# A change to a kernel

A Trainium2 kernel in raw Bass. Each change is traced through the code before it is run; then its result is given, and at the end why.

## The inputs

From the reference program:

~~~python
kernel_name = 'mk_seq_preln_d1_jaxref_r8_dae108'
_drawn_inputs = setup_inputs
def setup_inputs(seed: int=0):
    np.random.seed(seed)
    _w = jnp.asarray
    def _L0_attn_setup():
        import jax, jax.numpy as jnp
        import numpy as np
        HIDDEN = 512
        HEADS = 32
        D_K = HIDDEN // HEADS
        key = jax.random.key(seed)
        ks = jax.random.split(key, 5)
        scale = 1.0 / np.sqrt(HIDDEN)
        x = jax.random.normal(ks[0], (2, 256, HIDDEN), dtype=jnp.float32)
        w_q = jax.random.uniform(ks[1], (HIDDEN, HIDDEN), jnp.float32, -scale, scale)
        w_k = jax.random.uniform(ks[2], (HIDDEN, HIDDEN), jnp.float32, -scale, scale)
        w_v = jax.random.uniform(ks[3], (HIDDEN, HIDDEN), jnp.float32, -scale, scale)
        w_o = jax.random.uniform(ks[4], (HIDDEN, HIDDEN), jnp.float32, -scale, scale)
        return {'x': x, 'w_q': w_q, 'w_k': w_k, 'w_v': w_v, 'w_o': w_o}
    _L0_attn_in = _L0_attn_setup()
    def _L0_ffn_setup():
        import jax, jax.numpy as jnp
        import numpy as np
        H, F, E, K = (512, 800, 8, 2)
        B, S = (1, 64)
        key = jax.random.key(seed)
        k0, k1, k2, k3, k4 = jax.random.split(key, 5)
        x = jax.random.normal(k0, (B, S, H), dtype=jnp.float32)
        gate_w = jax.random.normal(k1, (E, H), dtype=jnp.float32) * 0.02
        w1 = jax.random.normal(k2, (E, F, H), dtype=jnp.float32) * 0.02
        w3 = jax.random.normal(k3, (E, F, H), dtype=jnp.float32) * 0.02
        w2 = jax.random.normal(k4, (E, H, F), dtype=jnp.float32) * 0.02
        return {'x': x, 'gate_w': gate_w, 'w1': w1, 'w2': w2, 'w3': w3}
    _L0_ffn_in = _L0_ffn_setup()
    _d = {'L0_attn_x': _L0_attn_in['x'], 'L0_attn_w_q': _L0_attn_in['w_q'], 'L0_attn_w_k': _L0_attn_in['w_k'], 'L0_attn_w_v': _L0_attn_in['w_v'], 'L0_attn_w_o': _L0_attn_in['w_o'], 'L0_ffn_gate_w': _L0_ffn_in['gate_w'], 'L0_ffn_w1': _L0_ffn_in['w1'], 'L0_ffn_w2': _L0_ffn_in['w2'], 'L0_ffn_w3': _L0_ffn_in['w3']}
    _x0 = _d['L0_attn_x']
    _d['L0_attn_x'] = jax.random.normal(jax.random.fold_in(jax.random.key(seed), 1), (2, 512, 512), dtype=_x0.dtype)
    del _x0
    return _d
def setup_inputs(seed=0):
    import zlib
    import numpy as np
    out = dict(_drawn_inputs(seed))
    spreads = {}
    factors = {'L0_attn_w_q': 5.831,
     'L0_attn_w_k': 4.907,
     'L0_attn_w_v': 3.023,
     'L0_attn_w_o': 3.0,
     'L0_ffn_gate_w': 3.956,
     'L0_ffn_w1': 3.502,
     'L0_ffn_w2': 3.421,
     'L0_ffn_w3': 3.413}
    for name, (base, spread) in spreads.items():
        noise = np.random.default_rng([zlib.crc32(name.encode()), seed]).standard_normal(out[name].shape)
        drawn = base * np.exp(spread * noise) if base else spread * noise
        out[name] = jnp.asarray(drawn.astype(out[name].dtype))
    for name, factor in factors.items():
        out[name] = (out[name] * factor).astype(out[name].dtype)
    return out
~~~

## The kernel

This version passes the check below. Parts that the changes do not touch are left out, as marked.

~~~python
import concourse.bass as bass
from concourse import mybir
from contextlib import ExitStack
P = 128
B, S, HID = 2, 512, 512
NH, D = 32, 16
T = B * S
NT = T // P
TPB = S // P
HC = HID // P
E, F, TOPK = 8, 800, 2
FC = -(-F // P)
# ... lines 13 to 21 left out
SUBS = 3
CAP_0 = 2 * P
# ... lines 24 to 36 stand in the diff
LOADS = ((0, 2), (2, 4), (4, NU))
W13 = (FC - 1) * UNIT + TUNIT
PARTS = 3
EPS = 1e-5
def moe_layer(nc: bass.Bass, x, wq, wk, wv, wo, gw, w13, w2, w2t, out):
# ... lines 42 to 44 left out
    ALU, ACT, AX = mybir.AluOpType, mybir.ActivationFunctionType, mybir.AxisListType
    xn2_dram = nc.dram_tensor("xn2_rows", [1 + T, HID], f32, kind="Internal").ap()
    ctx = ExitStack()
    with ctx:
        def sem(name):
            return ctx.enter_context(nc.semaphore(name))
        def sb(c, name, shape, dt=f32):
            return c.enter_context(nc.sbuf_tensor(name, shape, dt))
# ... lines 53 to 72 left out
        dump_1 = sb(ctx, "dump_1", [P, NSUB])
# ... lines 74 to 137 left out
        second = sb(ctx, "second", [P, NT])
# ... lines 139 to 142 left out
        wtok = sb(ctx, "wtok", [P, TOPK, NT])
        pick = sb(ctx, "pick", [P, TOPK, NT, E])
        picks = sb(ctx, "picks", [P, NT, E], bf16)
        full = sb(ctx, "full", [P, E, SUBS])
        key = sb(ctx, "key", [P, E])
        above = sb(ctx, "above", [P, E, E])
# ... lines 149 to 164 stand in the diff
        ends = sb(ctx, "ends", [P, E])
        slot_e = sb(ctx, "slot_e", [P, NT, E])
        slot_p = sb(ctx, "slot_p", [P, TOPK, NT, E])
        slot_f = sb(ctx, "slot_f", [P, TOPK, NT])
        scaled_i = sb(ctx, "scaled_i", [P, TOPK, NT], i32)
        sub_i = sb(ctx, "sub_i", [P, TOPK, NT], i32)
        slot_row = sb(ctx, "slot_row", [P, TOPK, NT])
        slot_sub = sb(ctx, "slot_sub", [P, TOPK, NT])
# ... lines 173 to 191 left out
        passed = sb(ctx, "passed", [P, E, E])
        tile_f = sb(ctx, "tile_f", [P, MT])
# ... lines 194 to 253 left out
        s_xg = [sem(f"s_xg{m}") for m in range(SUBS)]
        s_xt, s_xh, s_xl = (sem(n) for n in ("s_xt", "s_xh", "s_xl"))
        s_ug, s_up, s_silu, s_act = (sem(n) for n in ("s_ug", "s_up", "s_silu", "s_act"))
        s_ah, s_al = (sem(n) for n in ("s_ah", "s_al"))
        s_down, s_yt, s_yr, s_ye = (sem(n) for n in ("s_down", "s_yt", "s_yr", "s_ye"))
        s_last = sem("s_last")
        s_add = [sem(f"s_add{m}") for m in range(SUBS)]
# ... lines 261 to 283 left out
        def job_read(eng, n):
            if jobs[n][0] in "tqk":
                eng.wait_ge(s_jd, d_count[n])
            eng.wait_ge(s_ja, a_count[n])
# ... lines 288 to 302 left out
        max_banks = [ps2[:, 0, :], ps2[:, 1, :], ps_m[:, :]]
        turn_of = {t: n for n, t in enumerate(turns)}
# ... lines 305 to 322 stand in the diff
            return u * UNIT, UNIT if u < NU - 1 else TUNIT
        y_banks = (ps_o[:, :], ps2[:, 0, :], ps2[:, 1, :])
        def rows_bank(i, m):
            return (ps_m[:, :], ps2[:, 0, :], ps2[:, 1, :])[m] if isinstance(i, int) and i == 0 else (
# ... lines 327 to 329 left out
        def max_bank_free(eng, g, what):
            n = turn_of[g, what] - 3
            if n >= 0:
                before, what = turns[n]
                if what in ("maxima", "projection", "router"):
                    eng.wait_ge({"maxima": s_mr, "projection": s_res, "router": s_t2e}[what], before + 1)
                else:
                    eng.wait_ge(s_mx, before * 16 + what + 1)
# ... lines 338 to 340 left out
        def _(sp):
            x_t = x.rearrange("(n p) h -> p n h", p=P)
            for half, done in ((0, s_x[0]), (1, s_x_more)):
                at = slice(half * TPB // 2, (half + 1) * TPB // 2)
                sp.dma_start(x_sb[:, at, :], x_t[:, at, :]).then_inc(done, 16)
# ... lines 346 to 348 left out
            for to, w, done in zip(w_raw[1:], (wk, wv), s_w[1:]):
                sp.dma_start(to, w.rearrange("p (c e) -> p c e", c=HC)).then_inc(done, 16)
# ... lines 351 to 431 left out
            def load2(e, cond):
                sp.dma_start(w2_sb[:, 0:FC - 1, :].rearrange("p c f -> p (c f)"),
                             w2[bass.ds(e, 1), :, :].rearrange("a p n -> (a p) n"), cond=cond).then_inc(s_w2, 16)
                sp.dma_start(w2_sb[0:STACK, FC - 1, :],
                             w2t[bass.ds(e, 1), :, :].broadcast_to([3, FTAIL, HID]), cond=cond).then_inc(s_w2, 16)
            def ahead(i):
                e, new = of_tile(i)
                for q, (_, u1) in enumerate(LOADS):
                    sp.wait_ge(s_lo13, NU * (i - 1) + u1)
                    load13(q, e, new)
                for h in range(3):
                    sp.wait_ge(s_lo2[h], i)
                load2(e, new)
# ... lines 445 to 447 left out
            load2(0, None)
            for b in range(B):
# ... lines 450 to 465 stand in the diff
            pool.memset(ident[:, :], 0.0).then_inc(s_zero, 1)
            pool.memset(before_b[:, :], 1.0).then_inc(s_zero, 1)
            pool.memset(rec_row[:, :], 0.0).then_inc(s_zero, 1)
            pool.wait_ge(s_zero, 3)
            pool.affine_select(out=ident[:, :], in_=ident[:, :], compare_op=ALU.not_equal, fill=1.0,
                               base=0, pattern=[[-1, P]], channel_multiplier=1).then_inc(s_const, 1)
            pool.affine_select(out=before_b[:, :], in_=before_b[:, :], compare_op=ALU.is_gt, fill=0.0,
                               base=0, pattern=[[1, P]], channel_multiplier=-1).then_inc(s_const, 1)
# ... lines 474 to 485 left out
            pool.iota(sub_of[:, :], pattern=[[1, NSUB]], base=0, channel_multiplier=0,
                      allow_small_or_imprecise_dtypes=True).then_inc(s_const, 1)
            pool.iota(full_at[:, :, :], pattern=[[0, E], [CAP_MORE, SUBS]], base=0, channel_multiplier=0,
                      allow_small_or_imprecise_dtypes=True).then_inc(s_const, 1)
            pool.iota(key_bias[:, 1:E], pattern=[[-1, E - 1]], base=E - 1, channel_multiplier=0,
                      allow_small_or_imprecise_dtypes=True).then_inc(s_const, 1)
            pool.memset(key_bias[:, 0:1], float(2 * E * T)).then_inc(s_const, 1)
            pool.memset(cap_bias[:, 1:E], float(CAP + STEP)).then_inc(s_const, 1)
            pool.memset(cap_bias[:, 0:1], float(CAP_0)).then_inc(s_const, 1)
            pool.iota(token_parts[:, 0, :, :], pattern=[[0, TOPK], [P, NT]], base=0, channel_multiplier=0,
# ... lines 496 to 504 stand in the diff
            pool.wait_ge(s_zt, 1)
            pool.affine_select(out=e_before[:, :, :], in_=e_before[:, :, :], compare_op=ALU.is_gt, fill=0.0,
                               base=0, pattern=[[1, E], [-1, E]], channel_multiplier=0).then_inc(s_const, 1)
# ... lines 508 to 513 left out
            for g in range(NG):
# ... lines 515 to 517 left out
                pool.tensor_tensor(o_norm[:, g % 2, :], o_raw[:, g % 2, :], rec_all[:, :],
                                   ALU.mult).then_inc(s_on, 1)
                if g == 10:
# ... lines 521 to 523 left out
                    for c in range(HC):
                        pool.wait_ge(s_woh, c + 1)
                        pool.tensor_tensor(wo_lo[:, c, :], wo_sb[:, c, :], wo_hi[:, c, :].bitcast(f32),
                                           ALU.subtract).then_inc(s_wol, 1)
                if g % 2 == 1 and g < NG - 1:
                    c = g // 2
                    for done in s_oc:
                        pool.wait_ge(done, 16 * (c + 1))
                    pool.tensor_copy(o_hi[:, c, :], o_all[:, c, :]).then_inc(s_oh, 1)
                    pool.wait_ge(s_oh, c + 1)
                    pool.tensor_tensor(o_lo[:, c, :], o_all[:, c, :], o_hi[:, c, :].bitcast(f32),
                                       ALU.subtract).then_inc(s_ol, 1)
            pool.wait_ge(s_pv, TPB * NG)
            pool.memset(w2_sb[:, FC - 1, :], 0.0).then_inc(s_tail, 1)
            def gather(at, i):
                for m in range(subs_of(i)):
                    rows = rows_of_sub(i, m)
                    pool.indirect_dma_start(
                        out=xg[0:rows, m, :], out_offset=None, in_=xn2_dram[:, :],
                        in_offset=bass.IndirectOffsetOnAxis(ap=at[0:rows, m:m + 1], axis=0)).then_inc(s_xg[m], 16)
            def rows_in(i, count):
                n = subs_of(i)
                pool.tensor_copy(from_now[:, 0:n], from_row[:, bass.ds(sub_at(i), n)]).then_inc(s_now, 1)
# ... lines 547 to 558 stand in the diff
                        out=out[:, :], out_offset=bass.IndirectOffsetOnAxis(ap=to_now[0:rows, m:m + 1], axis=0),
                        in_=y_sb[0:rows, m, :], in_offset=None, compute_op=ALU.add).then_inc(s_add[m], 16)
            def added(i):
                for m in range(SUBS):
                    count = landed(i, m)
                    if not (isinstance(count, int) and count == 0):
                        pool.wait_ge(s_add[m], 16 * count)
# ... lines 566 to 568 left out
            pool.tensor_tensor(carrier[:, SUBS:], dump_1[:, 0:1], dump_1[:, 0:1], ALU.add).then_inc(s_sent, 1)
            pool.wait_ge(s_where, 3)
# ... lines 571 to 591 stand in the diff
            def three(o, x_hi, x_lo, w_hi, w_lo, start, stop):
                pe.matmul(o, x_hi, w_hi, start=start, stop=False)
# ... lines 594 to 797 left out
            def slots():
                for k in range(TOPK):
                    pe.wait_ge(s_hot, k + 1)
                    for t in range(NT):
                        last = pe.matmul(ps2[:, 0, 0:NSUB], row_hot[:, k, t, :], token_of[:, k, t, :],
                                         start=(k == 0 and t == 0), stop=(k == TOPK - 1 and t == NT - 1))
                last.then_inc(s_inv, 1)
            def slot_weights():
                for k in range(TOPK):
                    pe.wait_ge(s_heavy, k + 1)
                    for t in range(NT):
                        last = pe.matmul(ps_m[:, 0:PARTS * NSUB], row_hot[:, k, t, :],
                                         weight_of[:, k, t, :, :].rearrange("p a m -> p (a m)"),
                                         start=(k == 0 and t == 0), stop=(k == TOPK - 1 and t == NT - 1))
                last.then_inc(s_invw, 1)
# ... lines 813 to 837 stand in the diff
                        pe.wait_ge(s_act, NU * i)
                    at, size = unit_at(u)
                    wide = size // (2 * HC)
                    pair = 2 * (u % 2)
                    if u < NU - 1:
                        for half, done in ((0, s_ug), (1, s_up)):
                            if u >= 2:
                                pe.wait_ge((s_silu, s_act)[half], NU * i + u - 1)
                            for c in range(HC):
                                w = slice(at + (half * HC + c) * wide, at + (half * HC + c + 1) * wide)
                                last = three(ps4[:, pair + half, 0:cap], w13_hi[:, w], w13_lo[:, w], xgT_hi[:, c, 0:cap],
                                             xgT_lo[:, c, 0:cap], c == 0, c == HC - 1)
                            last.then_inc(done, 1)
                    else:
                        pe.wait_ge(s_silu, NU * i + u - 1)
                        for c in range(HC):
                            w = slice(at + 2 * c * wide, at + 2 * (c + 1) * wide)
                            last = three(ps4[0:2 * wide, pair, 0:cap], w13_hi[:, w], w13_lo[:, w], xgT_hi[:, c, 0:cap],
                                         xgT_lo[:, c, 0:cap], c == 0, c == HC - 1)
                        last.then_inc(s_up, 1)
            def rows_out(i):
                pe.wait_ge(s_yt, HC * (i + 1))
                for m in range(subs_of(i)):
                    rows = rows_of_sub(i, m)
# ... lines 862 to 865 left out
            def down(i, h):
                first = isinstance(i, int) and i == 0
                if h >= 2:
                    pe.wait_ge(s_yt, HC * i + h - 1)
                elif not first:
                    pe.wait_ge(s_ye, subs_ahead(i - 1) + min(h + 2, subs_of(i - 1)))
                cap = cap_of(i)
                o, cols = ps2[:, h % 2, 0:cap], slice(h * P, (h + 1) * P)
                for c in range(FC):
# ... lines 875 to 878 left out
                    if c < FC - 1:
                        three(o, w2_hi[:, c, cols], w2_lo[:, c, cols], act_hi[:, c, 0:cap], act_lo[:, c, 0:cap], c == 0, False)
                    else:
                        if h == 0:
                            pe.wait_ge(s_lo2[2], i + 1)
                        pe.matmul(o, w2_hi[0:STACK, c, cols], act_hi[0:STACK, c, 0:cap],
# ... lines 885 to 891 stand in the diff
                        pe.wait_ge(s_lo2[c // (FC // 2)], i + 1)
                    if m == 0:
                        pe.wait_ge(s_al, NU * i + c + 1)
                    if c < FC - 1:
                        three(y_banks[m][0:n, :], act_hi[:, c, rows], act_lo[:, c, rows], w2_hi[:, c, :],
                              w2_lo[:, c, :], c == 0, False)
                    else:
                        if m == 0:
# ... lines 900 to 908 stand in the diff
                        down(i, h)
                else:
                    for m in range(2):
                        down_last(i, m)
# ... lines 913 to 925 stand in the diff
                a.wait_ge(s_var, n)
# ... lines 927 to 987 left out
            def split13(i, u):
                first = isinstance(i, int) and i == 0
                a.wait_ge(s_w13[min(u // 2, len(LOADS) - 1)], 16 * (i + 1))
                if not first:
                    a.wait_ge(s_up, NU * (i - 1) + u + 1)
                at = slice(unit_at(u)[0], sum(unit_at(u)))
                a.activation(w13_hi[:, at], w13_sb[:, at], ACT.Copy).then_inc(s_hi13, 1)
# ... lines 995 to 997 left out
            for done in s_oc:
                a.wait_ge(done, 16 * NG // 2)
# ... lines 1000 to 1005 left out
            split13(0, 0)
# ... lines 1007 to 1012 left out
            parts_out(1, TPB - 1)
# ... lines 1014 to 1021 stand in the diff
                first = isinstance(i, int) and i == 0
# ... lines 1023 to 1029 left out
                elif not first:
                    a.wait_ge(s_act, NU * i)
                if tail:
                    a.activation(gate[FTAIL:2 * FTAIL, u % 2, 0:cap], ps4[0:FTAIL, 2 * (u % 2), 0:cap],
                                 ACT.Silu).then_inc(s_silu, 1)
                else:
# ... lines 1036 to 1043 stand in the diff
                    at = slice(FTAIL, 2 * FTAIL)
                    a.activation(act_hi[0:FTAIL, u, 0:cap], act[at, u % 2, 0:cap], ACT.Copy)
                    a.activation(act_hi[at, u, 0:cap], act[at, u % 2, 0:cap], ACT.Copy).then_inc(s_ah, 1)
            def rows_hi(i, m):
                a.wait_ge(s_xt, subs_ahead(i) + m + 1)
                if not (isinstance(i, int) and i == 0):
                    a.wait_ge(s_up, NU * i)
                rows = rows_of_sub(i, m)
                a.activation(xgT_hi[:, :, m * P:m * P + rows],
                             rows_bank(i, m).rearrange("p (c t) -> p c t", c=HC)[:, :, 0:rows],
                             ACT.Copy).then_inc(s_xh, 1)
            def hidden_out(i, h):
                a.wait_ge(s_down, HC * i + h + 1)
                if isinstance(i, int) and i == 0:
                    a.wait_ge(s_init, 16 * (SUBS + 1))
                else:
# ... lines 1060 to 1092 stand in the diff
                        for u in ((2,), (3, 4), (5,), (6,))[h]:
                            split13(i + 1, u)
# ... lines 1095 to 1114 stand in the diff
            def link(ins):
                chain[0] += 1
                ins.then_inc(s_dve, 1)
                v.wait_ge(s_dve, chain[0])
# ... lines 1119 to 1122 left out
            def variance(t0, t1):
# ... lines 1124 to 1126 left out
                v.tensor_scalar(rstd[:, t0:t1], aggr[:, t0:t1, 1], EPS, None, ALU.add).then_inc(s_var, 1)
            def scaled(to, x, t0, t1, done):
# ... lines 1129 to 1131 left out
                for t in range(t0, t1):
                    v.tensor_scalar(to[:, t, :], x[:, t, :], aggr[:, t, 0:1], rstd[:, t:t + 1],
                                    ALU.subtract, ALU.mult).then_inc(done, 1)
            def weights(which):
                v.wait_ge(s_wh, which + 1)
                at = slice(P if which == 0 else 0, HID)
                v.tensor_tensor(w_lo[which][:, :, at], w_raw[which][:, :, at], w_hi[which][:, :, at].bitcast(f32),
                                ALU.subtract).then_inc(s_wl, 1)
# ... lines 1140 to 1152 left out
            v.tensor_tensor(w_lo[0][:, :, 0:P], w_raw[0][:, :, 0:P], w_hi[0][:, :, 0:P].bitcast(f32),
                            ALU.subtract).then_inc(s_wql, 1)
            scaled(x_sb, x_sb, 2, TPB, s_xn)
            for n, (kind, b, i) in enumerate(jobs):
# ... lines 1157 to 1164 left out
                if kind == "t":
                    v.wait_ge(s_ja, a_count[n])
                    at = slice(i * P, (i + 1) * P)
                    v.tensor_tensor(xnT_lo[:, :, at], job_bank[n].rearrange("p (c t) -> p c t", c=HC),
                                    xnT_hi[:, :, at].bitcast(f32), ALU.subtract).then_inc(s_jd, 1)
                elif kind in "qk":
                    hi, lo = (q_hi, q_lo) if kind == "q" else (k_hi, k_lo)
                    v.wait_ge(s_ja, a_count[n])
                    v.tensor_tensor(lo[:, b * HC + i, :], job_bank[n], hi[:, b * HC + i, :].bitcast(f32),
                                    ALU.subtract).then_inc(s_jd, 1)
# ... lines 1175 to 1177 left out
            def residual(t):
# ... lines 1179 to 1181 left out
                v.tensor_tensor(x1[:, t, :], o, x1[:, t, :], ALU.add).then_inc(s_res, 1)
# ... lines 1183 to 1186 left out
            for s in range(0, NG + 2):
# ... lines 1188 to 1190 left out
                for u2 in range(16):
# ... lines 1192 to 1194 left out
                    if u2 == 1 and g >= 0:
                        v.wait_ge(s_so[g % 2], 16 * (g // 2 + 1))
                        v.reciprocal(sum_rec[:, g % 2, :], sum_rec[:, g % 2, :]).then_inc(s_rc, 1)
                        if s == NG - 1:
                            residual(0)
                            v.tensor_reduce(chunk_sum[:, :], ident[:, :].rearrange("p (c k) -> p c k", c=HC)[:, :, 0:E]
                                            .rearrange("p c e -> p e c"), AX.X, ALU.max).then_inc(s_sum, 1)
# ... lines 1202 to 1217 left out
            v.tensor_tensor(o_lo[:, NG // 2 - 1, :], o_all[:, NG // 2 - 1, :], o_hi[:, NG // 2 - 1, :].bitcast(f32),
                            ALU.subtract).then_inc(s_endl, 1)
# ... lines 1220 to 1228 left out
            def split13(i, u):
                v.wait_ge(s_hi13, NU * i + u + 1)
                if not (isinstance(i, int) and i == 0):
                    v.wait_ge(s_up, NU * (i - 1) + u + 1)
                at = slice(unit_at(u)[0], sum(unit_at(u)))
                v.tensor_tensor(w13_lo[:, at], w13_sb[:, at], w13_hi[:, at].bitcast(f32),
                                ALU.subtract).then_inc(s_lo13, 1)
# ... lines 1236 to 1250 left out
            v.tensor_tensor(picks[:, :, :], pick[:, 0, :, :], pick[:, 1, :, :], ALU.add).then_inc(s_pick, 1)
            v.tensor_tensor(gap[:, :], top[:, :, 1], top[:, :, 0], ALU.subtract).then_inc(s_lsh, 1)
# ... lines 1253 to 1260 left out
            v.tensor_tensor(row_hot_0[:, :, :], row_of[:, :].unsqueeze(1).broadcast_to([P, NT, P]),
                            row_0[:, :].unsqueeze(2).broadcast_to([P, NT, P]), ALU.is_equal).then_inc(s_hot_0, 1)
            v.wait_ge(s_rank, 1)
            count_e = ps2[:, 0, 0:E]
            per_expert = lambda a: a.unsqueeze(1).broadcast_to([P, NT, E])
# ... lines 1266 to 1270 left out
            v.tensor_tensor(beyond[:, 0, :, :], ps_m[:, 0:NT * E].rearrange("p (t e) -> p t e", e=E),
                            per_expert(cap_e[:, :]), ALU.subtract)
            link(v.tensor_tensor(over[:, :], count_e, cap_e[:, :], ALU.subtract))
            v.wait_ge(s_inv_0, 1)
            v.tensor_copy(from_row_0[:, :], ps4[:, 0, 0:2]).then_inc(s_where, 1)
            link(v.tensor_tensor(full[:, :, :], over[:, :].unsqueeze(2).broadcast_to([P, E, SUBS]), full_at[:, :, :],
                                 ALU.is_gt))
            link(v.tensor_reduce(c_f[:, :], full[:, :, :], AX.X, ALU.add))
            link(v.tensor_tensor(c_bef[:, :, :], e_before[:, :, :],
# ... lines 1280 to 1293 stand in the diff
            for k in range(TOPK):
                ins = v.tensor_tensor(slot_p[:, k, :, :], pick[:, k, :, :], slot_e[:, :, :], ALU.mult)
            link(ins)
            link(v.tensor_reduce(slot_f[:, :, :], slot_p[:, :, :, :], AX.X, ALU.add))
# ... lines 1298 to 1300 left out
            v.scalar_tensor_tensor(slot_row[:, :, :], slot_sub[:, :, :], -float(P), slot_f[:, :, :], ALU.mult, ALU.add)
            def experts_of_tiles():
# ... lines 1303 to 1315 stand in the diff
                link(v.tensor_tensor(new_f[:, 1:MT], tile_f[:, 1:MT], tile_f[:, 0:MT - 1], ALU.subtract))
                v.tensor_scalar(new_i[:, :], new_f[:, :], 0.0, None, ALU.not_equal).then_inc(s_slot, 1)
            def subs_hot():
                subs = sub_of[:, :].unsqueeze(1).broadcast_to([P, NT, NSUB])
                for k in range(TOPK):
                    ins = v.tensor_tensor(sub_hot[:, k, :, :], subs,
                                          slot_sub[:, k, :].unsqueeze(2).broadcast_to([P, NT, NSUB]), ALU.is_equal)
                link(ins)
            def tokens_of(k):
                v.tensor_tensor(token_of[:, k, :, :], sub_hot[:, k, :, :],
                                tokens[:, k, :].unsqueeze(2).broadcast_to([P, NT, NSUB]), ALU.mult)
            def rows_of(k):
                v.tensor_tensor(row_hot[:, k, :, :], row_of[:, :].unsqueeze(1).broadcast_to([P, NT, P]),
                                slot_row[:, k, :].unsqueeze(2).broadcast_to([P, NT, P]), ALU.is_equal).then_inc(s_hot, 1)
            def tables():
                v.wait_ge(s_inv, 1)
                v.tensor_copy(from_row[:, :], ps2[:, 0, 0:NSUB]).then_inc(s_where, 1)
                link(v.tensor_copy(inv[:, 0, :], ps2[:, 0, 0:NSUB]))
                link(v.scalar_tensor_tensor(empty[:, :], inv[:, 0, :], 0.0, dump_1[:, :], ALU.is_equal, ALU.mult))
                v.scalar_tensor_tensor(to_row[:, :], inv[:, 0, :], -1.0, empty[:, :],
                                       ALU.add, ALU.add).then_inc(s_where, 1)
# ... lines 1337 to 1346 left out
            def weights_of(k):
                for n in range(PARTS):
                    ins = v.tensor_tensor(weight_of[:, k, :, n, :], sub_hot[:, k, :, :],
                                          parts[:, n, k, :].unsqueeze(2).broadcast_to([P, NT, NSUB]), ALU.mult)
                ins.then_inc(s_heavy, 1)
            def weights_in():
                v.wait_ge(s_invw, 1)
                link(v.tensor_copy(weight_parts[:, :, :].rearrange("p a m -> p (a m)"), ps_m[:, 0:PARTS * NSUB]))
                link(v.tensor_tensor(inv[:, 1, :], weight_parts[:, 0, :], weight_parts[:, 1, :], ALU.add))
# ... lines 1356 to 1363 stand in the diff
                if h:
                    at = slice(FTAIL, 2 * FTAIL)
                    v.tensor_tensor(w2_hi[at, FC - 1, :], w2_sb[at, FC - 1, :], w2_hi[at, FC - 1, :].bitcast(f32),
                                    ALU.subtract).then_inc(s_lo2[2], 1)
            def rows_lo(i, m):
                v.wait_ge(s_xh, subs_ahead(i) + m + 1)
                if not (isinstance(i, int) and i == 0):
                    v.wait_ge(s_up, NU * i)
                rows = rows_of_sub(i, m)
                at = slice(m * P, m * P + rows)
                v.tensor_tensor(xgT_lo[:, :, at], rows_bank(i, m).rearrange("p (c t) -> p c t", c=HC)[:, :, 0:rows],
                                xgT_hi[:, :, at].bitcast(f32), ALU.subtract).then_inc(s_xl, 1)
            def gated(i, u, cap):
# ... lines 1377 to 1380 left out
                elif not (isinstance(i, int) and i == 0):
                    v.wait_ge(s_al, NU * i)
                pair = 2 * (u % 2)
                if u < NU - 1:
                    v.tensor_tensor(act[:, u % 2, 0:cap], gate[:, u % 2, 0:cap], ps4[:, pair + 1, 0:cap],
                                    ALU.mult).then_inc(s_act, 1)
                else:
                    at = slice(FTAIL, 2 * FTAIL)
                    v.tensor_tensor(act[at, u % 2, 0:cap], gate[at, u % 2, 0:cap], ps4[at, pair, 0:cap],
# ... lines 1390 to 1397 stand in the diff
                else:
# ... lines 1399 to 1418 stand in the diff
                        weights_of(0)
                    if second and u == 1:
                        weights_of(1)
                    if second and u == 2:
                        weights_in()
                    if u in (3, 4):
                        split2(i, u - 3)
# ... lines 1426 to 1432 stand in the diff
                        for u in ((0, 1), (2, 3), (4, 5, 6))[m]:
# ... lines 1434 to 1451 stand in the diff
    import concourse.bacc as bacc
    from concourse.bass_utils import run_bass_kernel_spmd
# ... lines 1454 to 1484 left out
~~~

## The check

Each version is built for the chip and then run in the instruction-level simulator with its race detector on. The run must end, and the outputs must be finite and agree with the reference within bounds. A version can fail by a data race, a semaphore race, a deadlock, NaN or inf, wrong values, a read of memory that it has not written, or a refusal by the build. The simulator fills memory that was never written with NaN and refuses most reads of bytes that still belong to an earlier tile.

## Change 1, to the kernel above

~~~diff
--- before.py
+++ after.py
@@ -24,13 +24,13 @@
 CAP = 302
 STEP = 12
 CAP_MORE = 2 * P
-CAPS = [CAP_0] + [CAP - STEP * n for n in range(E - 2)]
-CAP_LAST = CAP - STEP * (E - 2)
+CAPS = [CAP_0] + [CAP - STEP * n for n in range(E - 1)]
 EXTRA = 7
 MT = E + EXTRA
 THIRDS = sum(c > 2 * P for c in CAPS)
-LAST_AT = SUBS * (E - 2) + 2
-NSUB = LAST_AT + 2 * (EXTRA + 1)
+LAST = E - 1
+MORE_AT = SUBS * LAST + 2
+NSUB = MORE_AT + 2 * EXTRA
 UNIT = 2 * HC * P
 TUNIT = 2 * HC * FTAIL
 NU = FC
@@ -149,16 +149,11 @@
         place = sb(ctx, "place", [P, E])
         cap_e = sb(ctx, "cap_e", [P, E])
         over = sb(ctx, "over", [P, E])
-        shift_1 = sb(ctx, "shift_1", [P, 1])
-        shift_e = sb(ctx, "shift_e", [P, E])
-        base_e = sb(ctx, "base_e", [P, 2, E])
+        base_e = sb(ctx, "base_e", [P, E])
         over_at = sb(ctx, "over_at", [P, E])
         jump = sb(ctx, "jump", [P, E])
         beyond = sb(ctx, "beyond", [P, 2, NT, E])
         owner = sb(ctx, "owner", [P, 2, E, E])
-        late = sb(ctx, "late", [P, E])
-        rest_1 = sb(ctx, "rest_1", [P, 1])
-        rest = sb(ctx, "rest", [P, E])
         c_f = sb(ctx, "c_f", [P, E])
         c_bef = sb(ctx, "c_bef", [P, E, E])
         first = sb(ctx, "first", [P, E])
@@ -305,18 +300,23 @@
         def tiles_taken(eng):
             eng.wait_ge(s_slot, 1)
             return eng.value_load(more_i[0:1, 0:1], min_val=0, max_val=EXTRA) + E
-        def cap_of(i, last=False):
-            return CAP_LAST if last else CAPS[i] if isinstance(i, int) and i < E - 1 else CAP_MORE
+        def cap_of(i):
+            return CAPS[i] if isinstance(i, int) else CAP_MORE
         def subs_of(i):
             return -(-cap_of(i) // P)
-        def rows_of_sub(i, m, last=False):
-            return min(P, cap_of(i, last) - m * P)
+        def rows_of_sub(i, m):
+            return min(P, cap_of(i) - m * P)
         def thirds(i):
-            return sum(subs_of(n) == SUBS for n in range(i)) if isinstance(i, int) and i < E else THIRDS
+            return sum(subs_of(n) == SUBS for n in range(i)) if isinstance(i, int) else THIRDS
         def subs_ahead(i):
             return 2 * i + thirds(i)
         def sub_at(i):
-            return SUBS * i if isinstance(i, int) and i < E - 1 else 2 * (i - (E - 1)) + LAST_AT
+            return SUBS * i if isinstance(i, int) else 2 * (i - E) + MORE_AT
+        def downs_done(eng, i):
+            if not isinstance(i, int):
+                eng.wait_ge(s_last, 2 * (i - LAST))
+            elif i:
+                eng.wait_ge(s_down, HC * i)
         def landed(i, m):
             return i if m < 2 else thirds(i)
         def unit_at(u):
@@ -450,16 +450,16 @@
                 sp.wait_ge(s_xn2, TPB * (b + 1))
                 sp.dma_start(xn2_dram[1:1 + T, :].rearrange("(n p) h -> p n h", p=P)[:, b * TPB:(b + 1) * TPB, :],
                              xn2[:, b * TPB:(b + 1) * TPB, :]).then_inc(s_rows, 16)
+            for m in range(subs_of(0)):
+                sp.wait_ge(s_xg[m], 16)
             sp.dma_start(out[0:T, :].rearrange("(n p) h -> p n h", p=P), x1[:, :, :]).then_inc(s_init, 16)
             sp.wait_ge(s_slot, 1)
-            for m in range(subs_of(0)):
-                sp.wait_ge(s_xg[m], 16)
             for i in range(1, E):
                 ahead(i)
             n = tiles_taken(sp)
-            with sp.Fori(E - 1, MT - 1) as i:
-                with sp.If(i < n - 1):
-                    ahead(i + 1)
+            with sp.Fori(E, MT) as i:
+                with sp.If(i < n):
+                    ahead(i)
         @block.gpsimd
         def _(pool):
             pool.memset(idle_b[:, :], 1.0).then_inc(s_idle, 1)
@@ -496,9 +496,9 @@
                       allow_small_or_imprecise_dtypes=True).then_inc(s_const, 1)
             pool.iota(token_parts[:, 1, :, :], pattern=[[0, TOPK], [0, NT]], base=1, channel_multiplier=1,
                       allow_small_or_imprecise_dtypes=True).then_inc(s_const, 1)
-            pool.iota(dump_1[:, 0:SUBS * (E - 2)].rearrange("p (t m) -> p t m", m=SUBS), pattern=[[0, E - 2], [P, SUBS]],
+            pool.iota(dump_1[:, 0:SUBS * LAST].rearrange("p (t m) -> p t m", m=SUBS), pattern=[[0, LAST], [P, SUBS]],
                       base=T + 1, channel_multiplier=1, allow_small_or_imprecise_dtypes=True).then_inc(s_const, 1)
-            pool.iota(dump_1[:, SUBS * (E - 2):NSUB].rearrange("p (t m) -> p t m", m=2), pattern=[[0, EXTRA + 2], [P, 2]],
+            pool.iota(dump_1[:, SUBS * LAST:NSUB].rearrange("p (t m) -> p t m", m=2), pattern=[[0, EXTRA + 1], [P, 2]],
                       base=T + 1, channel_multiplier=1, allow_small_or_imprecise_dtypes=True).then_inc(s_const, 1)
             pool.memset(gw_pad[:, :, :], 0.0).then_inc(s_gz, 1)
             pool.memset(e_before[:, :, :], 1.0).then_inc(s_zt, 1)
@@ -547,12 +547,12 @@
                 pool.wait_ge(s_now, count)
                 pool.tensor_tensor(carrier[:, SUBS:], dump_1[:, 0:1], dump_1[:, 0:1], ALU.add)
                 gather(from_now, i)
-            def add_rows(i, count, last=False):
+            def add_rows(i, count):
                 n = subs_of(i)
                 pool.tensor_copy(to_now[:, 0:n], to_row[:, bass.ds(sub_at(i), n)]).then_inc(s_now, 1)
                 pool.wait_ge(s_now, count)
                 for m in range(n):
-                    rows = rows_of_sub(i, m, last)
+                    rows = rows_of_sub(i, m)
                     pool.wait_ge(s_ye, subs_ahead(i) + m + 1)
                     pool.tensor_tensor(carrier[:, m:m + 1], dump_1[:, 0:1], dump_1[:, 0:1], ALU.add)
                     pool.indirect_dma_start(
@@ -571,21 +571,18 @@
             pool.wait_ge(s_init, 16 * (SUBS + 1))
             pool.wait_ge(s_xt, subs_ahead(1))
             rows_in(1, 1)
-            for i in range(E - 1):
+            for i in range(E):
                 if i < E - 2:
                     pool.wait_ge(s_xt, subs_ahead(i + 2))
                     rows_in(i + 2, 2 * i + 2)
                 added(i)
-                add_rows(i, 2 * i + (3 if i < E - 2 else 2))
+                add_rows(i, 2 * i + 3 if i < E - 2 else E + i + 1)
             n = tiles_taken(pool)
-            with pool.Fori(E - 1, MT - 1) as i:
-                with pool.If(i < n - 1):
-                    pool.wait_ge(s_xt, subs_ahead(i + 1))
-                    rows_in(i + 1, 2 * i + 1)
+            with pool.Fori(E, MT) as i:
+                with pool.If(i < n):
+                    rows_in(i, 2 * i + 1)
                     added(i)
                     add_rows(i, 2 * i + 2)
-            added(n - 1)
-            add_rows(n - 1, 2 * (n - 1) + 1, last=True)
             added(n)
         @block.tensor
         def _(pe):
@@ -813,25 +810,27 @@
             def rows_in(i, m):
                 rows = rows_of_sub(i, m)
                 pe.wait_ge(s_xg[m], 16 * (landed(i, m) + 1))
-                first = isinstance(i, int) and i == 0
-                if not first:
+                if not isinstance(i, int):
+                    pe.wait_ge(s_ye, subs_ahead(i))
+                if not (isinstance(i, int) and i == 0):
                     pe.wait_ge(s_xl, subs_ahead(i) + max(m - 1, 0))
                 for c in range(HC):
                     last = pe.transpose(rows_bank(i, m)[:, c * P:c * P + rows], xg[0:rows, m, c * P:(c + 1) * P],
                                         ident[0:rows, 0:rows])
                 last.then_inc(s_xt, 1)
-            def up(i, cap):
+            def up(i):
+                cap = cap_of(i)
                 first = isinstance(i, int) and i == 0
                 second = isinstance(i, int) and i == 1
                 pe.wait_ge(s_xl, subs_ahead(i) + subs_of(i))
                 for u in range(NU):
-                    if u == 4 and first:
+                    if u == 3 and first:
                         slots()
-                    if u == 2 and second:
+                    if u == 3 and second:
                         slot_weights()
-                    if u == 3 and second:
+                    if u == 4 and second:
                         pe.wait_ge(s_weight, 1)
-                    if u == (3 if second else 1) and not first:
+                    if u == (4 if second else 1) and isinstance(i, int) and not first:
                         rows_out(i - 1)
                     pe.wait_ge(s_lo13, NU * i + u + 1)
                     if u == 0 and not first:
@@ -885,7 +884,7 @@
                                   start=False, stop=True).then_inc(s_down, 1)
             def down_last(i, m):
                 pe.wait_ge(s_ye, subs_ahead(i - 1) + m + 1)
-                n = rows_of_sub(i, m, last=True)
+                n = rows_of_sub(i, m)
                 rows = slice(m * P, m * P + n)
                 for c in range(FC):
                     if m == 0 and c in (0, FC // 2):
@@ -900,9 +899,9 @@
                             pe.wait_ge(s_lo2[2], i + 1)
                         pe.matmul(y_banks[m][0:n, :], act_hi[0:STACK, c, rows], w2_hi[0:STACK, c, :],
                                   start=False, stop=True).then_inc(s_last, 1)
-            def step(i, more=True):
-                up(i, cap_of(i, not more))
-                if more:
+            def step(i):
+                up(i)
+                if isinstance(i, int) and i < LAST:
                     for h in range(HC):
                         if h < subs_of(i + 1):
                             rows_in(i + 1, h)
@@ -913,13 +912,14 @@
             for m in range(subs_of(0)):
                 rows_in(0, m)
                 keep_warm(ps4[:, 1, :], (4, 6)[m])
-            for i in range(E - 1):
+            for i in range(E):
                 step(i)
             n = tiles_taken(pe)
-            with pe.Fori(E - 1, MT - 1) as i:
-                with pe.If(i < n - 1):
+            with pe.Fori(E, MT) as i:
+                with pe.If(i < n):
+                    for m in range(2):
+                        rows_in(i, m)
                     step(i)
-            step(n - 1, more=False)
         @block.scalar
         def _(a):
             def root(n, t0, t1):
@@ -1014,8 +1014,7 @@
             turned(7)
             def split2(i, h):
                 a.wait_ge(s_w2, 32 * (i + 1))
-                if not (isinstance(i, int) and i == 0):
-                    a.wait_ge(s_down, HC * i)
+                downs_done(a, i)
                 c = slice(FC // 2, FC) if h else slice(0, FC // 2)
                 a.activation(w2_hi[:, c, :], w2_sb[:, c, :], ACT.Copy).then_inc(s_hi2, 1)
             def silu(i, u, cap):
@@ -1036,8 +1035,7 @@
                     a.activation(gate[:, u % 2, 0:cap], ps4[:, 2 * (u % 2), 0:cap], ACT.Silu).then_inc(s_silu, 1)
             def inner_hi(i, u, cap):
                 a.wait_ge(s_act, NU * i + u + 1)
-                if not (isinstance(i, int) and i == 0):
-                    a.wait_ge(s_down, HC * i)
+                downs_done(a, i)
                 if u < NU - 1:
                     a.activation(act_hi[:, u, 0:cap], act[:, u % 2, 0:cap], ACT.Copy).then_inc(s_ah, 1)
                 else:
@@ -1060,33 +1058,34 @@
                     a.wait_ge(s_yr, subs_ahead(i))
                 cap = cap_of(i)
                 a.activation(yT[:, h, 0:cap], ps2[:, h % 2, 0:cap], ACT.Copy).then_inc(s_yt, 1)
-            def y_out(i, m, done, count, last=False):
+            def y_out(i, m, done, count):
                 a.wait_ge(done, count)
                 a.wait_ge(s_weight, 1)
                 free = landed(i, m)
                 if not (isinstance(free, int) and free == 0):
                     a.wait_ge(s_add[m], 16 * free)
-                rows = rows_of_sub(i, m, last)
+                rows = rows_of_sub(i, m)
                 a.activation(y_sb[0:rows, m, :], y_banks[m][0:rows, :], ACT.Copy,
                              scale=inv[0:rows, 1, bass.ds(sub_at(i) + m, 1)]).then_inc(s_ye, 1)
-            def step(i, more=True):
-                cap = cap_of(i, not more)
+            def step(i):
+                cap = cap_of(i)
+                follows = isinstance(i, int) and i < LAST
                 for u in range(NU):
                     silu(i, u, cap)
                     if 1 <= u < NU - 1:
                         inner_hi(i, u - 1, cap)
-                    if u == (3 if isinstance(i, int) and i == 1 else 1) and not (isinstance(i, int) and i == 0):
+                    if isinstance(i, int) and i and u == (4 if i == 1 else 1):
                         for m in range(subs_of(i - 1)):
                             y_out(i - 1, m, s_yr, subs_ahead(i - 1) + m + 1)
                     if u in (2, 3):
                         split2(i, u - 2)
-                    if more and u == 4:
+                    if follows and u == 4:
                         split13(i + 1, 0)
                         split13(i + 1, 1)
                     if u == NU - 2:
                         inner_hi(i, u, cap)
                 inner_hi(i, NU - 1, cap)
-                if more:
+                if follows:
                     for h in range(HC):
                         if h < subs_of(i + 1):
                             rows_hi(i + 1, h)
@@ -1095,20 +1094,23 @@
                         hidden_out(i, h)
                 else:
                     for m in range(2):
-                        y_out(i, m, s_last, m + 1, last=True)
+                        y_out(i, m, s_last, 2 * (i - LAST) + m + 1)
             for u in range(1, NU):
                 split13(0, u)
             a.wait_ge(s_lsh, 1)
             a.activation(second[:, :], gap[:, :], ACT.Exp).then_inc(s_lex, 1)
             for m in range(subs_of(0)):
                 rows_hi(0, m)
-            for i in range(E - 1):
+            for i in range(E):
                 step(i)
             n = tiles_taken(a)
-            with a.Fori(E - 1, MT - 1) as i:
-                with a.If(i < n - 1):
+            with a.Fori(E, MT) as i:
+                with a.If(i < n):
+                    for m in range(2):
+                        rows_hi(i, m)
+                    for u in range(NU):
+                        split13(i, u)
                     step(i)
-            step(n - 1, more=False)
         @block.vector
         def _(v):
             chain, norms = [0], [0]
@@ -1280,14 +1282,10 @@
                                  c_f[:, :].unsqueeze(1).broadcast_to([P, E, E]), ALU.mult))
             link(v.tensor_reduce(first[:, :], c_bef[:, :, :], AX.X, ALU.add))
             link(v.tensor_tensor(ends[:, :], first[:, :], c_f[:, :], ALU.add))
-            v.tensor_scalar(over_at[:, :], first[:, :], float(CAP_MORE), float(P * LAST_AT), ALU.mult, ALU.add)
-            link(v.tensor_scalar(shift_1[:, :], ends[:, E - 1:E], float(CAP_MORE), -float(P), ALU.mult, ALU.add))
-            link(v.scalar_tensor_tensor(shift_e[:, :], place[:, :], float(E - 1), shift_1[:, 0:1].broadcast_to([P, E]),
-                                        ALU.is_equal, ALU.mult))
-            link(v.tensor_tensor(base_e[:, 0, :], shift_e[:, :], cap_e[:, :], ALU.add))
-            link(v.scalar_tensor_tensor(base_e[:, 1, :], place[:, :], float(SUBS * P), base_e[:, 0, :], ALU.mult, ALU.add))
-            v.tensor_tensor(slot_e[:, :, :], beyond[:, 0, :, :], per_expert(base_e[:, 1, :]), ALU.add)
-            link(v.tensor_tensor(jump[:, :], over_at[:, :], base_e[:, 1, :], ALU.subtract))
+            v.tensor_scalar(over_at[:, :], first[:, :], float(CAP_MORE), float(P * MORE_AT), ALU.mult, ALU.add)
+            link(v.scalar_tensor_tensor(base_e[:, :], place[:, :], float(SUBS * P), cap_e[:, :], ALU.mult, ALU.add))
+            v.tensor_tensor(slot_e[:, :, :], beyond[:, 0, :, :], per_expert(base_e[:, :]), ALU.add)
+            link(v.tensor_tensor(jump[:, :], over_at[:, :], base_e[:, :], ALU.subtract))
             link(v.scalar_tensor_tensor(beyond[:, 1, :, :], beyond[:, 0, :, :], 0.0, per_expert(jump[:, :]),
                                         ALU.is_ge, ALU.mult))
             link(v.tensor_tensor(slot_e[:, :, :], slot_e[:, :, :], beyond[:, 1, :, :], ALU.add))
@@ -1303,13 +1301,9 @@
                 wide_p = place[:, :].unsqueeze(1).broadcast_to([P, E, E])
                 v.tensor_tensor(passed[:, :, :], ends[:, :].unsqueeze(1).broadcast_to([P, E, E]), tile_of[:, :, :], ALU.is_le)
                 link(v.tensor_tensor(owner[:, 0, :, :], wide_p, tile_of[:, :, :], ALU.is_equal))
-                v.tensor_reduce(late[:, :], passed[:, :, :], AX.X, ALU.add)
+                v.tensor_reduce(tile_f[:, E:MT], passed[:, 0:EXTRA, :], AX.X, ALU.add)
                 link(v.tensor_tensor(owner[:, 1, :, :], owner[:, 0, :, :], e_of[:, :, :], ALU.mult))
                 link(v.tensor_reduce(tile_f[:, 0:E], owner[:, 1, :, :], AX.X, ALU.add))
-                link(v.tensor_scalar(rest_1[:, :], tile_f[:, E - 1:E], -float(E), None, ALU.add))
-                link(v.scalar_tensor_tensor(rest[:, :], late[:, :], float(E), rest_1[:, 0:1].broadcast_to([P, E]),
-                                            ALU.is_equal, ALU.mult))
-                link(v.tensor_tensor(tile_f[:, E - 1:MT], late[:, :], rest[:, :], ALU.add))
                 v.tensor_copy(tile_i[:, :], tile_f[:, :])
                 v.tensor_copy(more_i[:, :], ends[:, E - 1:E])
                 v.tensor_copy(new_f[:, 0:1], tile_f[:, 0:1])
@@ -1356,8 +1350,7 @@
                 v.tensor_tensor(inv[:, 1, :], inv[:, 1, :], weight_parts[:, 2, :], ALU.add).then_inc(s_weight, 1)
             def split2(i, h):
                 v.wait_ge(s_hi2, 2 * i + h + 1)
-                if not (isinstance(i, int) and i == 0):
-                    v.wait_ge(s_down, HC * i)
+                downs_done(v, i)
                 c = slice(FC // 2, FC - 1) if h else slice(0, FC // 2)
                 v.tensor_tensor(w2_lo[:, c, :], w2_sb[:, c, :], w2_hi[:, c, :].bitcast(f32),
                                 ALU.subtract).then_inc(s_lo2[h], 1)
@@ -1390,8 +1383,7 @@
                                     ALU.mult).then_inc(s_act, 1)
             def inner_lo(i, u, cap):
                 v.wait_ge(s_ah, NU * i + u + 1)
-                if not (isinstance(i, int) and i == 0):
-                    v.wait_ge(s_down, HC * i)
+                downs_done(v, i)
                 if u < NU - 1:
                     v.tensor_tensor(act_lo[:, u, 0:cap], act[:, u % 2, 0:cap], act_hi[:, u, 0:cap].bitcast(f32),
                                     ALU.subtract).then_inc(s_al, 1)
@@ -1399,20 +1391,18 @@
                     at = slice(FTAIL, 2 * FTAIL)
                     v.tensor_tensor(act_hi[2 * FTAIL:STACK, u, 0:cap], act[at, u % 2, 0:cap], act_hi[at, u, 0:cap].bitcast(f32),
                                     ALU.subtract).then_inc(s_al, 1)
-            def step(i, more=True):
-                opening = isinstance(i, int) and i == 0
-                second = isinstance(i, int) and i == 1
-                cap = cap_of(i, not more)
+            def step(i):
+                opening, second = (isinstance(i, int) and i == n for n in range(2))
+                cap = cap_of(i)
                 for u in range(NU):
                     gated(i, u, cap)
                     if 1 <= u < NU - 1:
                         inner_lo(i, u - 1, cap)
-                    if opening and u <= 3:
-                        split13(0, u + 3)
-                    if opening and u < TOPK:
-                        tokens_of(u)
-                        rows_of(u)
-                    if opening and u == 3:
+                    if opening and u <= NU - 3:
+                        split13(0, u + 2)
+                    if opening and u == 0:
+                        rows_of(1)
+                    if opening and u == 2:
                         tables()
                     if second and u == 0:
                         token_weights()
@@ -1426,7 +1416,7 @@
                     if u == NU - 2:
                         inner_lo(i, u, cap)
                 inner_lo(i, NU - 1, cap)
-                if more:
+                if isinstance(i, int) and i < LAST:
                     for m in range(SUBS):
                         if m < subs_of(i + 1):
                             rows_lo(i + 1, m)
@@ -1434,18 +1424,23 @@
                             split13(i + 1, u)
             v.wait_ge(s_sent, 1)
             split13(0, 1)
-            for m in range(subs_of(0)):
-                rows_lo(0, m)
+            subs_hot()
+            tokens_of(0)
+            rows_lo(0, 0)
+            tokens_of(1)
+            rows_lo(0, 1)
             experts_of_tiles()
-            split13(0, 2)
-            subs_hot()
-            for i in range(E - 1):
+            rows_of(0)
+            for i in range(E):
                 step(i)
             n = tiles_taken(v)
-            with v.Fori(E - 1, MT - 1) as i:
-                with v.If(i < n - 1):
+            with v.Fori(E, MT) as i:
+                with v.If(i < n):
+                    for m in range(2):
+                        rows_lo(i, m)
+                    for u in range(NU):
+                        split13(i, u)
                     step(i)
-            step(n - 1, more=False)
 def kernel(L0_attn_x, L0_attn_w_q, L0_attn_w_k, L0_attn_w_v, L0_attn_w_o,
            L0_ffn_gate_w, L0_ffn_w1, L0_ffn_w2, L0_ffn_w3):
     import numpy as np
~~~

### Trace

1. The diff, hunk by hunk.
- Constants: CAPS gets 8 entries; LAST = 7, MORE_AT = 23, NSUB goes from 36 to 37.
- Scratch: shift, late and rest go; base_e shrinks to [P, E].
- Helpers: `last` is dropped; sub_at changes; downs_done (s_down or s_last) is new.
- SP: the s_xg waits precede the out DMA; the loop becomes 8..14.
- Pool: dump_1 iotas, add_rows, the static loop over 8 tiles, new s_now counts, the dynamic loop.
- PE: an s_ye wait in rows_in, slots at u==3, slot_weights at u==3, rows_out(0) at u==4, and down_last for LAST and every extra tile.
- ACT: downs_done, y_out counts on s_last, the extra loop with rows_hi and split13.
- DVE: slot arithmetic, tile_f, a new order around tile 0, the extra loop.

2. Tile sizes. CAPS = 256, 302, 290, 278, 266, 254, 242, 230. Subs are 2,3,3,3,3,2,2,2, so THIRDS = 4. subs_ahead(7) = 14+4 = 18 and subs_ahead(8) = 20, equal to the sum over tiles 0 to 7. Static and register formulas agree at the join.

3. Columns. sub_at(7) = 21, so tile 7 holds 21 and 22; tile 8 starts at 23, and tile 14 ends at 36, the last of 37. The dump_1 iotas cover 0:21 (7 times 3) and 21:37 (8 times 2). PARTS*NSUB = 111 fp32 columns stay within one bank. The bounds hold.

4. Slots. `slot_e` is beyond plus base, hence rank + 384*place; past the cap, jump turns it into rank - cap + 256*first + 128*23. over_at is unlinked, but base_e follows it on DVE and is linked before jump reads both. passed precedes a linked owner before the reduce into tile_f[:, 8:15] (7 columns from passed 0:7), and tile_f[:, 0:8] comes from a linked reduce. All 15 columns are written before tile_i. Unused extra tiles carry expert 8, but ahead(i) sits under `sp.If(i < n)`.

5. DVE order at tile 0. Does slots() starve? It needs s_hot 1 and 2: rows_of(0) comes before step(0) and rows_of(1) at u==0. token_of is written for both k earlier on the same queue. slots precedes PE unit 3; tables() follows gated(0,2), which needs only unit 2. split13(0,2) follows gated(0,0), and PE unit 2 waits for it through s_lo13 >= 3; units 0 and 1 do not need it. No cycle here.

6. PSUM at tile 0. slots writes ps2[:, 0], the bank of rows_bank(0,1); up(0) has waited for s_xl = 2, so those reads are over. The head of down(0,0) is partly left out, so its wait on s_al is unseen.

7. Tile 1. weights_in on DVE at u==2 waits for s_invw. PE reaches slot_weights after unit 2 and needs s_heavy 2, set by u==1. Then PE waits for s_weight at u==4, runs rows_out(0), and ACT calls y_out(0,m) after silu(1,4), which unit 4 feeds. The order closes, and ps_m is read before later transposes because PE waited for s_weight.

8. SP. The out DMA now waits for s_xg >= 16. Pool sends s_sent after its first gather section, and the s_init wait stands later in Pool's stream. The gather call itself is in left-out lines, but the old SP code waited for the same counts before ahead(1).

9. Extra tiles on PE, ACT and DVE. For i = 8, downs_done waits for s_last >= 2, and down_last(7,0) and (7,1) give exactly 2. PE rows_in waits for s_ye >= 20, all y_out of tiles 0 to 7. y_out(8,m) waits for s_last 3 and 4. act_hi, act_lo, w2_hi and w2_lo are guarded by the same s_last. These agree.

10. Pool's s_now, counted by hand. rows_in and add_rows each do one `.then_inc(s_now, 1)` and then `pool.wait_ge(s_now, count)`.
- rows_in(1, 1): value 1, wait 1.
- i=0: rows_in(2, 2) gives 2; add_rows count 3, value 3.
- i=1: rows_in(3, 4) gives 4; add_rows 5, value 5.
- i=5: rows_in(7, 12) gives 12; add_rows 13, value 13.
- i=6: `if i < E - 2` is false, so there is no rows_in. add_rows increments to 14. Its count is `E + i + 1` = 8 + 6 + 1 = 15.

Does the conditional expression parse otherwise? It reads (2*i + 3) if i < 6 else (E + i + 1), so 15 stands.

11. Could an unseen increment make up the one? The old code at i=6 used `2 * i + 2` = 14, and its next two counts were rows_in 15 and add_rows 16 at i=7: one per call, starting from zero. The new stream has 7 rows_in and 8 add_rows before the dynamic loop, 15 increments in all, while the last static count is 16 and the first dynamic one is 17. Every count from i=6 on is one too high. The only shown increment of s_now that could bring 15 is in add_rows(7), behind the blocked wait on the same queue.

12. What the block does. Pool stops in add_rows(6) before its scatters. ACT reaches y_out(7, 0), whose wait is `s_add[m], 16 * free` = 112; only tiles 0 to 5 have been added, giving 96. ACT stops, and PE, if n > 8, stops in rows_in(8,0), where s_xg[0] stays below 144. The stop does not depend on routing or timing, since tile 6 is static.

13. Weighing. Slot arithmetic, bounds, the s_last counts and the reordered tile 0 show no fault in the printed lines. The s_now count is wrong on every schedule: 15 awaited with 14 reachable. The forecast is a hang on the Pool queue at tile 6, found when the simulator can make no progress.

Verdict before the run: it deadlocks (chance of passing: 3 in 100).

### Result

The version deadlocked.

~~~text
DeadlockException: Deadlock detected!
simulate(): machine quiescent with 6 timeline(s) still parked — deadlock:
  Core 0: PL waits for an instruction of its own.
  The program has branches, so an instruction said to be still to come may never run.
  Core 0: PL is stuck at I-1385 (EventSemaphore, just before kernel.py:557): s_now (Sem212) is 14 and must be >= 15. PL I-1398 (TensorCopy, kernel.py:552) would add 1, but comes 8 instructions after this wait, on the same engine; 2 more instructions would add to it.
  Core 0: PE is stuck at I-9467 (EventSemaphore): barrier_Pool_Activation_PE_DVE_SP_release (Sem97) is 0 and must be >= 1. PL I-9474 (EventSemaphore) would add 4, but comes 52 instructions after I-1385, where PL is stuck.
  Core 0: SP is stuck at I-9471 (EventSemaphore): barrier_Pool_Activation_PE_DVE_SP_release (Sem97) is 0 and must be >= 1. PL I-9474 (EventSemaphore) would add 4, but comes 52 instructions after I-1385, where PL is stuck.
  Core 0: ACT is stuck at I-7497 (Activation, kernel.py:1068): s_add0 (Sem209) is 96 and must be >= 112. PL I-1389 (DMACopy, kernel.py:558) would add 16, but comes 3 instructions after I-1385, where PL is stuck; 2 more instructions would add to it.
  Core 0: DVE is stuck at I-9469 (EventSemaphore): barrier_Pool_Activation_PE_DVE_SP_release (Sem97) is 0 and must be >= 1. PL I-9474 (EventSemaphore) would add 4, but comes 52 instructions after I-1385, where PL is stuck.
~~~

## Trying a fix

Step 10 found this fault. `s_now` is 14 where Pool needs 15 at kernel.py:557, because the changed count `E + i + 1` exceeds the calls by one at i=6. The same slip sits in the extra loop's `2 * i + 1` and `2 * i + 2`; all three counts must drop by one.

~~~diff
--- before.py
+++ after.py
@@ -577,11 +577,11 @@
                     rows_in(i + 2, 2 * i + 2)
                 added(i)
-                add_rows(i, 2 * i + 3 if i < E - 2 else E + i + 1)
+                add_rows(i, 2 * i + 3 if i < E - 2 else E + i)
             n = tiles_taken(pool)
             with pool.Fori(E, MT) as i:
                 with pool.If(i < n):
-                    rows_in(i, 2 * i + 1)
+                    rows_in(i, 2 * i)
                     added(i)
-                    add_rows(i, 2 * i + 2)
+                    add_rows(i, 2 * i + 1)
             added(n)
         @block.tensor
~~~

The calls now count 14 at tile 6 and 15 at tile 7, then 16 and 17 at tile 8 and two more for each further tile, so each wait equals its own increment. No memory or semaphore is added. The risk lies in what the stop hid: the last tile's adds and the register-indexed loop, whose bank choice is partly left out. The printed `s_ye` and `s_last` waits order the reuse of the buffers, so a pass is likely. Chance of passing: 85 in 100.

The patched version passed the check.

The run confirms that the static loop's waits are met and the block ends; the patched version was not run on a chip. The patch cures the fault, and neither an overlap nor a part of the change is lost. The two counts in Pool's `Fori(E, MT)` rest on the arithmetic: with PE, SP and DVE at one barrier in the failing run, extra tiles were likely not taken, and no run tested that hunk alone.

## Why change 1 failed

The deciding rule, from the code and the message: a wait is met only by increments that can run before it. Before the change, the branch without `rows_in` had its own count, `2 * i + 2`, so each wait asked for exactly the total reached with its own call's increment. The Trainium skill's page on hangs lists an unsatisfiable semaphore wait as a cause of hangs. A chip would hang too; not run.

The trace in hindsight. Step 10 decided it, and step 11 rightly excluded a missing increment. Step 12's values for ACT match the message. Step 12 made PE's stop in `rows_in(8,0)` conditional on n > 8; PE is parked at a barrier, which fits a run with no extra tile. Steps 6 and 8 rested partly on left-out lines, the head of `down` and the first gather call; the patched version leaves both as they are.

To carry over. When a loop is peeled or extended and its waits carry literal counts, count the increments of each semaphore, from whichever queue they come, at each branch change and at the join with the dynamic loop, and compare every wait with the total that can be reached before it.
